# Hand-over from the projection phase to the FFN phase: engine order, early gather of group 0, table windows and waits on the sync queue

A Trainium2 kernel in raw Bass, reviewed for correctness before it was run.

## The reference

~~~python
import numpy as np
import jax
import jax.numpy as jnp
def _softmax(x, axis=-1):
    return jax.nn.softmax(x, axis=axis)
def _gelu(x):
    return jax.nn.gelu(x, approximate=True)
def _silu(x):
    return jax.nn.silu(x)
def _sigmoid(x):
    return jax.nn.sigmoid(x)
def _layernorm(x, axis=-1, eps=1e-05):
    m = jnp.mean(x, axis=axis, keepdims=True)
    v = jnp.var(x, axis=axis, keepdims=True)
    return (x - m) / jnp.sqrt(v + eps)
def _scatter_add(tgt, idx, src, axis=0):
    return tgt.at[idx].add(src)
def _segment_sum(src, seg, n):
    return jax.ops.segment_sum(src, seg, n)
kernel_name = 'mk_xattn_ffn_d1_seqx_r2_d386d2'
def setup_inputs(seed: int=0):
    np.random.seed(seed)
    _w = jnp.asarray
    def _rec_inputs():
        import jax
        import jax.numpy as jnp
        _rk = jax.random.key(seed)
        x = -0.0003929 + 0.9999 * jax.random.normal(jax.random.fold_in(_rk, 1), (1, 4096, 512), jnp.float32)
        _lenS = 4096 - jax.random.randint(jax.random.fold_in(_rk, 7), (1,), 0, max(1, 4096 // 4) + 1, jnp.int32)
        _lenS2 = 3202 - jax.random.randint(jax.random.fold_in(_rk, 8), (1,), 0, max(1, 3202 // 4) + 1, jnp.int32)
        _ctx_2048P = jax.random.normal(jax.random.fold_in(_rk, 11), (1, 16, 1024), jnp.float32)
        _ctx_2048c = jax.random.dirichlet(jax.random.fold_in(_rk, 511), 0.3 * jnp.ones((16,), jnp.float32), (1, 3202))
        _ctx_2048t = jnp.einsum('bsk,bkd->bsd', _ctx_2048c, _ctx_2048P)
        _ctx_2048t = _ctx_2048t * jax.lax.rsqrt(jnp.mean(jnp.square(_ctx_2048t)) + 1e-12) * 0.953939
        ctx_2048 = 4.13588e-05 + 0.999923 * (_ctx_2048t + 0.3 * jax.random.normal(jax.random.fold_in(_rk, 611), (1, 3202, 1024), jnp.float32))
        _validS = jnp.arange(4096)[None, :] < _lenS[:, None]
        _validS2 = jnp.arange(3202)[None, :] < _lenS2[:, None]
        _causal = jnp.tril(jnp.ones((4096, 4096), dtype=bool))
        mask_BxS2_if0 = jnp.where(jnp.ones((1, 3202), dtype=bool), 4, 0).astype(jnp.int32)
        return (x, ctx_2048, mask_BxS2_if0)
    x, ctx_2048, mask_BxS2_if0 = _rec_inputs()
    def _L0_xattn_setup():
        import jax, jax.numpy as jnp
        import numpy as np
        B, L, P = (4, 2048, 512)
        D_MODEL = 512
        D_GLOBAL = 1024
        HEADDIM = 32
        EPSILON = 0.001
        RMS_EPS = 1e-05
        def rmsnorm(x, g, eps=RMS_EPS):
            var = jnp.mean(jnp.square(x), axis=-1, keepdims=True)
            return x * jax.lax.rsqrt(var + eps) * g
        def _hnet_depool(h, h_patch_full, patch_lens):
            h_patch = h_patch_full[..., :D_MODEL]
            bsz, plen = (h_patch.shape[0], h_patch.shape[1])
            seqlen = h.shape[1]
            logp = jnp.full((bsz, plen), -EPSILON, dtype=jnp.float32)
            bidx = jnp.cumsum(patch_lens, axis=1) - 1
            boundary_mask = jnp.zeros((bsz, seqlen), dtype=jnp.int32)
            boundary_mask = boundary_mask.at[jnp.arange(bsz)[:, None], bidx].set(1)
            dt = (-jnp.log(-jnp.expm1(logp))).astype(h_patch.dtype)
            x = h_patch / dt[..., None]
            n_heads = D_MODEL // HEADDIM
            A = -jnp.ones((n_heads,), dtype=jnp.float32)
            bcoef = jnp.exp(logp).astype(h_patch.dtype)
            x4 = x.reshape(bsz, plen, n_heads, HEADDIM)
            a = jnp.exp(dt[:, :, None] * A[None, None, :])
            u = (dt * bcoef)[:, :, None, None] * x4
            a_b = jnp.broadcast_to(a[..., None], u.shape)
            def comb(lft, rgt):
                aL, uL = lft
                aR, uR = rgt
                return (aL * aR, uL * aR + uR)
            _, s = jax.lax.associative_scan(comb, (a_b, u), axis=1)
            depool = s.reshape(bsz, plen, D_MODEL)
            plug = jnp.clip(jnp.cumsum(boundary_mask, axis=1) - 1, 0, plen - 1)
            depool_out = depool[jnp.arange(bsz)[:, None], plug]
            return depool_out + h
        key = jax.random.key(seed)
        k1, k2, k3, k4 = jax.random.split(key, 4)
        embeds = jax.random.normal(k1, (B, L, D_MODEL), dtype=jnp.float32)
        patch_embeds = jax.random.normal(k2, (B, P, D_GLOBAL), dtype=jnp.float32)
        patch_lens = jnp.full((B, P), L // P, dtype=jnp.int64)
        W_in = jax.random.normal(k3, (D_MODEL, D_MODEL), dtype=jnp.float32) * 0.02
        b_in = jnp.zeros((D_MODEL,), dtype=jnp.float32)
        g_res = jnp.ones((D_MODEL,), dtype=jnp.float32)
        g_init = jnp.ones((D_GLOBAL,), dtype=jnp.float32)
        return {'embeds': embeds, 'patch_embeds': patch_embeds, 'patch_lens': patch_lens, 'W_in': W_in, 'b_in': b_in, 'g_res': g_res, 'g_init': g_init}
    _L0_xattn_all = _L0_xattn_setup()
    _L0_xattn_in = {k: v for k, v in _L0_xattn_all.items() if k in ('W_in', 'b_in', 'g_res', 'g_init')}
    del _L0_xattn_all
    def _L0_ffn_setup():
        import jax, jax.numpy as jnp
        import numpy as np
        N_EMBD = 512
        N_STATE = 2048
        key = jax.random.key(seed)
        k_x, k_w1, k_b1, k_w2, k_b2 = jax.random.split(key, 5)
        x = jax.random.normal(k_x, (4, 1024, N_EMBD), dtype=jnp.float32)
        w1 = jax.random.normal(k_w1, (N_EMBD, N_STATE), dtype=jnp.float32) * (1.0 / np.sqrt(N_EMBD))
        b1 = jax.random.normal(k_b1, (N_STATE,), dtype=jnp.float32) * 0.02
        w2 = jax.random.normal(k_w2, (N_STATE, N_EMBD), dtype=jnp.float32) * (1.0 / np.sqrt(N_STATE))
        b2 = jax.random.normal(k_b2, (N_EMBD,), dtype=jnp.float32) * 0.02
        return {'x': x, 'w1': w1, 'b1': b1, 'w2': w2, 'b2': b2}
    _L0_ffn_all = _L0_ffn_setup()
    _L0_ffn_in = {k: v for k, v in _L0_ffn_all.items() if k in ('w1', 'b1', 'w2', 'b2')}
    del _L0_ffn_all
    return {'x': x, 'ctx_2048': ctx_2048, 'mask_BxS2_if0': mask_BxS2_if0, 'L0_xattn_W_in': _L0_xattn_in['W_in'], 'L0_xattn_b_in': _L0_xattn_in['b_in'], 'L0_xattn_g_res': _L0_xattn_in['g_res'], 'L0_xattn_g_init': _L0_xattn_in['g_init'], 'L0_ffn_w1': _L0_ffn_in['w1'], 'L0_ffn_b1': _L0_ffn_in['b1'], 'L0_ffn_w2': _L0_ffn_in['w2'], 'L0_ffn_b2': _L0_ffn_in['b2']}
def reference(x, ctx_2048, mask_BxS2_if0, L0_xattn_W_in, L0_xattn_b_in, L0_xattn_g_res, L0_xattn_g_init, L0_ffn_w1, L0_ffn_b1, L0_ffn_w2, L0_ffn_b2):
    import jax
    import jax.numpy as jnp
    def _L0_xattn_ref(embeds, patch_embeds, patch_lens, W_in, b_in, g_res, g_init):
        import jax, jax.numpy as jnp
        import numpy as np
        B, L, P = (4, 2048, 512)
        D_MODEL = 512
        D_GLOBAL = 1024
        HEADDIM = 32
        EPSILON = 0.001
        RMS_EPS = 1e-05
        def rmsnorm(x, g, eps=RMS_EPS):
            var = jnp.mean(jnp.square(x), axis=-1, keepdims=True)
            return x * jax.lax.rsqrt(var + eps) * g
        def _hnet_depool(h, h_patch_full, patch_lens):
            h_patch = h_patch_full[..., :D_MODEL]
            bsz, plen = (h_patch.shape[0], h_patch.shape[1])
            seqlen = h.shape[1]
            logp = jnp.full((bsz, plen), -EPSILON, dtype=jnp.float32)
            bidx = jnp.cumsum(patch_lens, axis=1) - 1
            boundary_mask = jnp.zeros((bsz, seqlen), dtype=jnp.int32)
            boundary_mask = boundary_mask.at[jnp.arange(bsz)[:, None], bidx].set(1)
            dt = (-jnp.log(-jnp.expm1(logp))).astype(h_patch.dtype)
            x = h_patch / dt[..., None]
            n_heads = D_MODEL // HEADDIM
            A = -jnp.ones((n_heads,), dtype=jnp.float32)
            bcoef = jnp.exp(logp).astype(h_patch.dtype)
            x4 = x.reshape(bsz, plen, n_heads, HEADDIM)
            a = jnp.exp(dt[:, :, None] * A[None, None, :])
            u = (dt * bcoef)[:, :, None, None] * x4
            a_b = jnp.broadcast_to(a[..., None], u.shape)
            def comb(lft, rgt):
                aL, uL = lft
                aR, uR = rgt
                return (aL * aR, uL * aR + uR)
            _, s = jax.lax.associative_scan(comb, (a_b, u), axis=1)
            depool = s.reshape(bsz, plen, D_MODEL)
            plug = jnp.clip(jnp.cumsum(boundary_mask, axis=1) - 1, 0, plen - 1)
            depool_out = depool[jnp.arange(bsz)[:, None], plug]
            return depool_out + h
        h = rmsnorm(embeds, g_res)
        h = jnp.einsum('bld,ed->ble', h, W_in) + b_in
        h_patch = rmsnorm(patch_embeds, g_init)
        return _hnet_depool(h, h_patch, patch_lens)
    def _L0_ffn_ref(x, w1, b1, w2, b2):
        import jax, jax.numpy as jnp
        import numpy as np
        N_EMBD = 512
        N_STATE = 2048
        h = jax.nn.gelu(jnp.einsum('bse,eh->bsh', x, w1) + b1, approximate=False)
        return jnp.einsum('bsh,he->bse', h, w2) + b2
    x = x + _L0_xattn_ref(_layernorm(x, axis=-1), ctx_2048, mask_BxS2_if0, L0_xattn_W_in, L0_xattn_b_in, L0_xattn_g_res, L0_xattn_g_init)
    x = x + _L0_ffn_ref(_layernorm(x, axis=-1), L0_ffn_w1, L0_ffn_b1, L0_ffn_w2, L0_ffn_b2)
    return x
_drawn_inputs = setup_inputs
def setup_inputs(seed=0):
    import zlib
    import numpy as np
    out = dict(_drawn_inputs(seed))
    spreads = {'L0_xattn_b_in': (0.0, 0.1), 'L0_xattn_g_res': (1.0, 0.2), 'L0_xattn_g_init': (1.0, 0.2)}
    factors = {'L0_ffn_b1': 6.752, 'L0_ffn_b2': 4.808}
    for name, (base, spread) in spreads.items():
        noise = np.random.default_rng([zlib.crc32(name.encode()), seed]).standard_normal(out[name].shape)
        drawn = base * np.exp(spread * noise) if base else spread * noise
        out[name] = jnp.asarray(drawn.astype(out[name].dtype))
    for name, factor in factors.items():
        out[name] = (out[name] * factor).astype(out[name].dtype)
    return out
~~~

## The kernel before

This version deadlocked:

~~~text
DeadlockException: Deadlock detected!
simulate(): machine quiescent with 5 timeline(s) still parked — deadlock:
  core 0 I-1449: parked on SemWait { wait: SyncWait { sync_type: semaphore, id: 148, ant_name: Some("h_used"), wait_mode: sem_ge_imm, wait_value: Some(32), wait_reg: None }, receive_overhead_ns: 4 }
  core 0 I-2494: parked on SemWait { wait: SyncWait { sync_type: semaphore, id: 144, ant_name: Some("n_ready"), wait_mode: sem_ge_imm, wait_value: Some(33), wait_reg: None }, receive_overhead_ns: 12 }
  core 0 I-350: parked on SemWait { wait: SyncWait { sync_type: semaphore, id: 149, ant_name: Some("acc_read"), wait_mode: sem_ge_imm, wait_value: Some(32), wait_reg: None }, receive_overhead_ns: 0 }
  core 0 I-4531: parked on SemWait { wait: SyncWait { sync_type: semaphore, id: 148, ant_name: Some("h_used"), wait_mode: sem_ge_imm, wait_value: Some(32), wait_reg: None }, receive_overhead_ns: 11 }
  core 0 I-880: parked on SemWait { wait: SyncWait { sync_type: semaphore, id: 161, ant_name: Some("mv_b_ready"), wait_mode: sem_ge_imm, wait_value: Some(4), wait_reg: None }, receive_overhead_ns: 8 }
  Core 0: PE waits for DVE, DVE waits for PE.
  The program has branches, so an instruction said to be still to come may never run.
[cut]
~~~

Parts that the change does not touch are left out, as marked.

~~~python
import math
from contextlib import ExitStack
import concourse.bass as bass
from concourse import mybir
ALU = mybir.AluOpType
ACT = mybir.ActivationFunctionType
F32 = mybir.dt.float32
F32R = mybir.dt.float32r
BF16 = mybir.dt.bfloat16
I32 = mybir.dt.int32
U32 = mybir.dt.uint32
P = 128
S, D, HID = 4096, 512, 2048
CTX, DG = 3202, 1024
TI = 4
GR = P * TI
NG = S // GR
NT = S // P
K = D // P
M = HID // P
PT = 8
NPAIR = NT // PT
R = 4
BLK = P * R
HIST = 16
HP = HIST // R
NB = 7
STEP = BLK - HIST
START1 = CTX - BLK - STEP * (NB - 2)
FIRST_ROWS = START1 + HIST
MJ = 26
WCH = 8
WC = 2048
LN_EPS = 1e-5
RMS_EPS = 1e-5
A = -math.expm1(-0.001)
B_COEF = math.exp(-0.001)
CREDIT = 2
# ... lines 39 to 41 left out
class Tally:
    def __init__(self, sem):
        self.sem, self.n, self.base = sem, 0, 0
    def inc(self, ins):
        ins.then_inc(self.sem, 1)
        self.n += 1
        return self.base + self.n
    def looped(self, i, first, per):
        self.entered, self.per = self.n, per
        self.base = (i - first) * per
    def left(self, turns):
        assert self.n - self.entered == self.per, (self.n - self.entered, self.per)
        self.base = 0
        self.n = self.entered + turns * self.per
def xattn_ffn(nc, x, ctx, mask, w_in, b_in, g_res, g_init, w1, b1, w2, b2, out):
# ... lines 57 to 63 left out
    x1_dram = nc.dram_tensor("x1_part", [NG, P, TI, D], F32, kind="Internal").ap()
    table = nc.dram_tensor("scan_table", [CTX, D], F32, kind="Internal").ap()
    es = ExitStack()
    with es:
        def sb(name, shape, dt=F32):
            return es.enter_context(nc.sbuf_tensor(name, shape, dt))
        def sem(name):
            return es.enter_context(nc.semaphore(name))
        HEAD = 2 * WCH * WC * 4
        KB = 1024
        SLAB = HEAD + (16 + 8 + 8 + 8 + 4 + 2 + 4 + 4 + 8 + 4 + 2 + 2) * KB
        slab = sb("slab", [P, SLAB // 4])
        at = [nc.sbuf_base - SLAB]
        def place(name, shape, dt=F32, size=0, offset=None):
            where = at[0] if offset is None else offset
            t = nc.alloc_sbuf_tensor_at(name, shape, dt, offset=where)
# ... lines 80 to 164 left out
        def bank(name):
            return es.enter_context(nc.psum_tensor(name, [P, 512], F32))
# ... lines 167 to 172 left out
        xa_loaded = [sem(f"xa_loaded{i}") for i in range(PT)]
        xb_stored = [sem(f"xb_stored{i}") for i in range(2)]
        w_loaded = [sem(f"w_loaded{i}") for i in range(WCH)]
        cl_loaded = sem("cl_loaded")
        ch_loaded = [sem(f"ch_loaded{i}") for i in range(2)]
        table_stored = sem("table_stored")
        x_next_loaded = sem("x_next_loaded")
        gathered = [sem(f"gathered{i}") for i in range(2)]
        out_stored = sem("out_stored")
        consts_made = sem("consts_made")
        mask_cleared = sem("mask_cleared")
        tot_ready = sem("tot_ready")
        tot_summed = sem("tot_summed")
# ... lines 186 to 188 left out
        cnt_summed = sem("cnt_summed")
        plug_ready = sem("plug_ready")
        band_ready = sem("band_ready")
        win_t = sem("win_t")
        win_hi_done = sem("win_hi_done")
# ... lines 194 to 200 left out
        h_used = sem("h_used")
        acc_read = sem("acc_read")
        w_hi_done = sem("w_hi_done")
        w_lo_done = sem("w_lo_done")
        w_late = sem("w_late")
        sq_done = sem("sq_done")
        rc_ready = sem("rc_ready")
        scaled = sem("scaled")
        l3_ready = sem("l3_ready")
        carried = sem("carried")
        block_ready = sem("block_ready")
        idx_ready = sem("idx_ready")
        x1_ready = sem("x1_ready")
        mv_b_ready = sem("mv_b_ready")
        rb_ready = sem("rb_ready")
        x_cur_ready = sem("x_cur_ready")
        ffn1_done = sem("ffn1_done")
        gelu_done = sem("gelu_done")
        h_split = sem("h_split")
        act_self = sem("act_self")
        dve_self = sem("dve_self")
        pool_self = sem("pool_self")
        block = es.enter_context(nc.Block())
        def block_start(b):
            return START1 + STEP * (b - 1)
        @block.sync
        def _(sp):
            sp.wait_ge(mask_cleared, 1)
            full = CTX // MJ
            sp.dma_start(mask_i[0:full, :], mask_v[0:full * MJ].rearrange("(p j) -> p j", j=MJ)).then_inc(mask_loaded, 16)
            sp.dma_start(mask_i[full:full + 1, 0:CTX - full * MJ],
                         mask_v[full * MJ:CTX].rearrange("(p j) -> p j", p=1)).then_inc(mask_loaded, 16)
            sp.dma_start(xa[:, 0, :], x_v[0, :, 0, :]).then_inc(xa_loaded[0], 16)
            sp.dma_start(win_raw[:], win_v).then_inc(win_loaded, 16)
            for t in range(1, PT - 1):
                sp.dma_start(xa[:, t, :], x_v[t // TI, :, t % TI, :]).then_inc(xa_loaded[t], 16)
            def load_low_half(b, first_row):
                if not isinstance(b, int) or b >= 1:
                    sp.wait_ge(table_stored, 16 * b + 16)
                rows = ctx_v[bass.ds(first_row, BLK), :].rearrange("(p j) d -> p j d", j=R)
                sp.dma_start(cl[:], rows[:, :, 0:D]).then_inc(cl_loaded, 16)
            def load_high_half(b, first_row, j):
                if j >= 2:
                    sp.wait_ge(sq_done, R * b + j - 1)
                rows = ctx_v[bass.ds(first_row, BLK), :].rearrange("(p j) d -> p j d", j=R)
                sp.dma_start(ch[:, j % 2, :], rows[:, j, D:DG]).then_inc(ch_loaded[j % 2], 16)
            def store_block(b, first_row):
                sp.wait_ge(block_ready, b + 1)
                if isinstance(b, int) and b == 0:
                    whole = FIRST_ROWS // R
                    sp.dma_start(table[0:whole * R, :].rearrange("(p j) d -> p j d", j=R),
                                 cl[0:whole, :, :]).then_inc(table_stored, 16)
                    sp.dma_start(table[whole * R:FIRST_ROWS, :].rearrange("(p j) d -> p j d", p=1),
                                 cl[whole:whole + 1, 0:FIRST_ROWS - whole * R, :]).then_inc(table_stored, 16)
                else:
                    sp.dma_start(table[bass.ds(first_row + HIST, STEP), :].rearrange("(p j) d -> p j d", j=R),
                                 cl[HP:P, :, :]).then_inc(table_stored, 16)
            def pair(h, first_row, last=False):
                for t in range(PT):
                    n = PT * h + t
                    if t == 0:
                        load_low_half(h, first_row)
                        load_high_half(h, first_row, 0)
                        load_high_half(h, first_row, 1)
                    if t in (1, 2):
                        load_high_half(h, first_row, t + 1)
                    if not (isinstance(h, int) and n == 0):
                        sp.wait_ge(acc_read, n)
                        v = (t - 1) % PT
                        g = 2 * h + (t - 1) // TI
                        sp.dma_start(x1_dram[g, :, v % TI, :], xb[:, v % 2, :]).then_inc(xb_stored[v % 2], 16)
                    if not last or t == 0:
                        u = (t + PT - 1) % PT
                        g = 2 * h + (t + PT - 1) // TI
                        sp.dma_start(xa[:, u, :], x_v[g, :, u % TI, :]).then_inc(xa_loaded[u], 16)
                    if t == PT - 1:
                        store_block(h, first_row)
                    if last and t == 1:
                        sp.wait_ge(xb_stored[0], 16 * 2)
                        sp.wait_ge(xb_stored[1], 16 * 2)
                        sp.wait_ge(plug_ready, 1)
                        sp.wait_ge(band_ready, 1)
                        sp.dma_start(x_next[:], x1_dram[0, :, :, :]).then_inc(x_next_loaded, 16)
            pair(0, 0)
            with sp.Fori(1, NPAIR - 1) as h:
                pair(h, block_start(h))
            pair(NPAIR - 1, block_start(NPAIR - 1), last=True)
            sp.wait_ge(acc_read, NT)
            sp.dma_start(x1_dram[NG - 1, :, TI - 1, :], xb[:, 1, :]).then_inc(xb_stored[1], 16)
            for s in xb_stored:
                sp.wait_ge(s, 16 * NT // 2)
            def group(g, scan, prep):
                if prep:
                    sp.wait_ge(x_cur_ready, g + 1)
                    sp.dma_start(x_next[:], x1_dram[g + 1, :, :, :]).then_inc(x_next_loaded, 16)
                if scan:
                    b = NPAIR + g
                    first_row = block_start(b)
                    load_low_half(b, first_row)
                    for j in range(R):
                        load_high_half(b, first_row, j)
                    store_block(b, first_row)
                for i in range(TI):
                    sp.wait_ge(acc_read, NT + TI * g + i + 1)
                    sp.dma_start(out_v[g, :, i, :], x_cur[:, i, :]).then_inc(out_stored, 16)
            with sp.Fori(0, NB - NPAIR) as g:
                group(g, True, True)
            with sp.Fori(NB - NPAIR, NG - 1) as g:
                group(g, False, True)
            group(NG - 1, False, False)
            sp.wait_ge(out_stored, 16 * TI * NG)
            sp.wait_ge(table_stored, 16 * (NB + 1))
        @block.gpsimd
        def _(pool):
            own = Tally(pool_self)
            def step(ins):
                wait_apart(pool, pool_self, own.inc(ins))
            pool.memset(ident[:], 0.0).then_inc(pool_self, 1)
            pool.memset(tri[:], 1.0).then_inc(pool_self, 1)
            pool.memset(band[:], 0.0).then_inc(pool_self, 1)
            own.n = 3
            pool.wait_ge(pool_self, 3)
            pool.affine_select(out=ident[:], in_=ident[:], compare_op=ALU.not_equal, fill=1.0, base=0,
                               pattern=[[-1, P]], channel_multiplier=1).then_inc(consts_made, 1)
            pool.affine_select(out=tri[:], in_=tri[:], compare_op=ALU.is_gt, fill=0.0, base=0,
                               pattern=[[1, P]], channel_multiplier=-1).then_inc(consts_made, 1)
            pool.memset(ones[:], 1.0).then_inc(consts_made, 1)
            pool.iota(iota_p[:], [[1, P]], base=0, channel_multiplier=0,
                      allow_small_or_imprecise_dtypes=True).then_inc(consts_made, 1)
            pool.memset(neg_half[:], -0.5).then_inc(pool_self, 1)
            own.n += 1
            for q in range(HP):
                step(pool.affine_select(out=band[:], in_=band[:], compare_op=ALU.not_equal, fill=A ** (R * q),
# ... lines 334 to 337 left out
                step(pool.tensor_scalar(va_a[:, t:t + 1], mv_a[:, t, 1:2], 1.0 + RMS_EPS, LN_EPS * RMS_EPS,
                                        ALU.mult, ALU.add))
                pool.tensor_tensor(ra[:, t:t + 1], va_a[:, t:t + 1], neg_half[:, 0:1], ALU.pow).then_inc(ra_ready, 1)
            def low_weights(c):
                pool.wait_ge(w_hi_done, c + 1)
                pool.tensor_tensor(w_lo[:, c, :], w_raw[:, c, :], w_hi[:, c, :].bitcast(F32),
                                   ALU.subtract).then_inc(w_lo_done, 1)
            def context_scale(b):
                pool.wait_ge(sq_done, R * b + R)
                step(pool.tensor_tensor(ss[:], ss_h[:], ss_l[:], ALU.add))
                step(pool.tensor_scalar(ss[:], ss[:], 1.0 / DG, RMS_EPS, ALU.mult, ALU.add))
                step(pool.tensor_tensor(rc[:], ss[:], neg_half[:], ALU.pow))
                pool.tensor_scalar(rc[:], rc[:], B_COEF, 1.0, ALU.mult, ALU.mult).then_inc(rc_ready, 1)
            def gather_indices(g):
                step(pool.tensor_copy(idx[:], plug[:, bass.ds(TI * g, TI)]))
            def gather(g, i, stored):
                wait_apart(pool, table_stored, stored)
                pool.indirect_dma_start(dep[:, i % 2, :], None, table, bass.IndirectOffsetOnAxis(
                    ap=idx[:, i:i + 1].bitcast(U32), axis=0)).then_inc(gathered[i % 2], 16)
            def add_context(g, i):
                pool.wait_ge(gathered[i % 2], 16 * (2 * g + i // 2 + 1))
                step(pool.tensor_tensor(dep[:, i % 2, :], dep[:, i % 2, :], g_init_b[:], ALU.mult))
                step(pool.tensor_tensor(dep[:, i % 2, :], dep[:, i % 2, :], b_in_b[:], ALU.add))
                ins = pool.tensor_tensor(x_next[:, i, :], x_next[:, i, :], dep[:, i % 2, :], ALU.add)
                ins.then_inc(x1_ready, 1)
                wait_apart(pool, x1_ready, TI * g + i + 1)
            def group_scale(g):
                wait_apart(pool, mv_b_ready, TI * (g + 1))
                step(pool.tensor_scalar(va_b[:], mv_b[:, :, 1], LN_EPS, 1.0, ALU.add, ALU.mult))
                pool.tensor_tensor(rb[:], va_b[:], neg_half[:], ALU.pow).then_inc(rb_ready, 1)
            def prepare(g, stored):
                gather_indices(g)
                for i in range(2):
                    gather(g, i, stored)
                pool.wait_ge(x_next_loaded, 16 * (g + 1))
                for i in range(TI):
                    add_context(g, i)
                    if i < 2:
                        gather(g, i + 2, stored)
            def pair(h, last=False):
                for t in range(PT):
                    n = PT * h + t
                    if not last or t + 2 < PT:
                        tile_scale(n + 2, (t + 2) % PT)
                    if t == 3 and not last:
                        low_weights(2 * h)
                    if t == 6 and not last:
                        low_weights(2 * h + 1)
                    if t == 4:
                        context_scale(h)
                    if last and t == 5:
                        pool.wait_ge(small_loaded, 16 * 5)
                        pool.wait_ge(plug_ready, 1)
                        prepare(0, 16 * 4)
                if last:
                    group_scale(0)
            tile_scale(0, 0)
            tile_scale(1, 1)
            pair(0)
            with pool.Fori(1, NPAIR - 1) as h:
                own.looped(h, 1, 16 // 2 + 3)
                pair(h)
            own.left(NPAIR - 2)
            pair(NPAIR - 1, last=True)
            pool.wait_ge(acc_read, NT)
            for c in (6, 7):
                pool.wait_ge(w_loaded[c], 16)
                step(pool.tensor_copy(w_hi[:, c, :], w_raw[:, c, :]))
                pool.tensor_tensor(w_lo[:, c, :], w_raw[:, c, :], w_hi[:, c, :].bitcast(F32),
                                   ALU.subtract).then_inc(w_late, 1)
            for s in xb_stored:
                pool.wait_ge(s, 16 * NT // 2)
            def group(g, scan, prep):
                pool.wait_ge(n_ready, NT + TI * (g + 1))
                if not isinstance(g, int) or g > 0:
                    pool.wait_ge(out_stored, 16 * TI * g + 1 if isinstance(g, int) else 16 * TI * g)
                pool.tensor_tensor(x_cur[:], x_next[:], b2_b[:].unsqueeze(1).to_broadcast([P, TI, D]),
                                   ALU.add).then_inc(x_cur_ready, 1)
                if scan:
                    context_scale(NPAIR + g)
                if prep:
                    prepare(g + 1, 16 * (g + 4) if scan else 16 * (NB + 1))
                    group_scale(g + 1)
            with pool.Fori(0, NB - NPAIR) as g:
                own.looped(g, 0, 3 + 1 + 2 * TI + 1)
                group(g, True, True)
            own.left(NB - NPAIR)
            with pool.Fori(NB - NPAIR, NG - 1) as g:
                own.looped(g, NB - NPAIR, 1 + 2 * TI + 1)
                group(g, False, True)
            own.left(NG - 1 - (NB - NPAIR))
            group(NG - 1, False, False)
        @block.scalar
        def _(act):
            own = Tally(act_self)
            act.dma_start(g_res_c[:], g_res.rearrange("(k p) -> p k", p=P),
                          allow_slow_non_contiguous=True).then_inc(small_loaded, 16)
            for c in range(WCH):
                v = w_raw[:, c, :]
                if c < 4:
                    act.dma_start(v, w1_v[c, :, :]).then_inc(w_loaded[c], 16)
                else:
                    act.dma_start(v.rearrange("p (m n) -> p m n", m=4), w2_v[c - 4, :, :, :]).then_inc(w_loaded[c], 16)
                if c == 0:
# ... lines 442 to 450 left out
            def tile_high(n, t):
                act.wait_ge(t_done, n + 1)
                if not isinstance(n, int) or n >= 2:
                    act.wait_ge(h_used, n - 1)
                act.activation(h_hi[:, t % 2, :], t_bank[t % 2][:], ACT.Copy).then_inc(t_hi, 1)
            def squares(b, j):
                act.wait_ge(ch_loaded[j % 2], 16 * (2 * b + j // 2 + 1))
                v = own.inc(act.activation(ch[:, j % 2, :], ch[:, j % 2, :], ACT.Square, accum_out=ss_h[:, j:j + 1]))
                act.wait_ge(act_self, v)
                if j == 0:
                    act.wait_ge(cl_loaded, 16 * (b + 1))
                act.activation(ch[:, j % 2, :], cl[:, j, :], ACT.Square, accum_out=ss_l[:, j:j + 1]).then_inc(sq_done, 1)
            def scale_rows(b):
                act.wait_ge(rc_ready, b + 1)
                for j in range(R):
                    act.activation(cl[:, j, :], cl[:, j, :], ACT.Copy, scale=rc[:, j:j + 1]).then_inc(scaled, 1)
            def pair(h, last=False):
                for t in range(PT):
                    n = PT * h + t
# ... lines 470 to 472 left out
                    if t == 5:
                        scale_rows(h)
                    if t in (2, 5) and not last:
                        half = t // 4
                        if not isinstance(h, int):
                            act.wait_ge(counted, 1)
                        act.wait_ge(w_lo_done, 2 * h + half) if not isinstance(h, int) else None
                        c = 2 * h + half
                        if isinstance(h, int):
                            act.wait_ge(w_loaded[c], 16)
                        act.activation(w_hi[:, c, :], w_raw[:, c, :], ACT.Copy).then_inc(w_hi_done, 1)
# ... lines 484 to 492 left out
            def transposed_high(g, i):
                act.wait_ge(t_done, NT + TI * g + i + 1)
                act.activation(xt_hi[:, :, i * P:(i + 1) * P], t_bank[i % 2][:].rearrange("p (k r) -> p k r", k=K),
                               ACT.Copy).then_inc(t_hi, 1)
            act.wait_ge(h_used, NT)
            for i in range(TI):
                transposed_high(0, i)
            def group(g, scan, prep):
                for m in range(M):
                    act.wait_ge(ffn1_done, M * g + m + 1)
                    act.wait_ge(h_used, NT + M * g + m - 1)
                    act.activation(h_hi[:, m % 2, :], h_bank[m % 2][:], ACT.Gelu, bias=b1_c[:, m:m + 1])
                    if not isinstance(g, int) or m > 0 or g > 0:
# ... lines 506 to 514 left out
            with act.Fori(0, NB - NPAIR) as g:
                own.looped(g, 0, R)
                group(g, True, True)
            own.left(NB - NPAIR)
            with act.Fori(NB - NPAIR, NG - 1) as g:
                group(g, False, True)
            group(NG - 1, False, False)
        @block.tensor
        def _(pe):
# ... lines 524 to 531 left out
            def transpose_first(n, t):
                pe.wait_ge(n_ready, n + 1)
                if not isinstance(n, int) or n >= 2:
                    pe.wait_ge(t_lo, n - 1)
                for k in range(K):
# ... lines 537 to 542 left out
            def project(n, t):
                pe.wait_ge(t_lo, n + 1)
                if not isinstance(n, int) or n >= TI:
                    pe.wait_ge(acc_read, n - TI + 1)
                for k in range(K):
                    c = slice(k * P, (k + 1) * P)
# ... lines 549 to 556 left out
            for j in range(MJ):
                ins = nc.tensor.matmul(h_bank[0][:, 0:NT], oh_p[:, j, :], oh_q[:, j, :], start=(j == 0), stop=(j == MJ - 1))
            ins.then_inc(counted, 1)
            pe.wait_ge(cnt_ready, 1)
            nc.tensor.matmul(h_bank[1][:, 0:NG], tri[:], row_tot[:], start=True, stop=True)
            nc.tensor.matmul(h_bank[1][:, 64:64 + NG], ones[:], row_tot[:], start=True, stop=True).then_inc(cnt_summed, 1)
            pe.wait_ge(win_lo_done, K)
            pe.wait_ge(win_hi_done, K)
            pe.wait_ge(band_ready, 1)
            def transpose_second(g, i):
                pe.wait_ge(n_ready, NT + TI * g + i + 1)
                pe.wait_ge(t_lo, NT + TI * g + i - 1)
                for k in range(K):
                    ins = nc.tensor.transpose(t_bank[i % 2][:, k * P:(k + 1) * P], n_rows[:, i, k * P:(k + 1) * P], ident[:])
                ins.then_inc(t_done, 1)
            def pair(h, last=False):
                for t in range(PT):
                    n = PT * h + t
                    if not last or t + 1 < PT:
                        transpose_first(n + 1, (t + 1) % PT)
                    elif last:
                        transpose_second(0, 0)
                    project(n, t)
                    if t == 6:
                        carry(h, h_bank[0][:])
            pair(0)
            with pe.Fori(1, NPAIR - 1) as h:
                pair(h)
            pair(NPAIR - 1, last=True)
            for i in range(1, TI):
                transpose_second(0, i)
            pe.wait_ge(w_lo_done, 6)
            pe.wait_ge(w_hi_done, 6)
            def ffn1(g, m):
                pe.wait_ge(gelu_done, M * g + m + 1)
                if m == 0:
                    pe.wait_ge(t_hi, NT + TI * (g + 1))
                    pe.wait_ge(t_lo, NT + TI * (g + 1))
                for k in range(K):
                    c = slice(m * P, (m + 1) * P)
                    ins = split_product(h_bank[m % 2][:], w_hi[:, k, c], w_lo[:, k, c], xt_hi[:, k, :], xt_lo[:, k, :],
                                        k == 0, k == K - 1)
                ins.then_inc(ffn1_done, 1)
            def ffn2(g, m):
                pe.wait_ge(h_split, M * g + m + 1)
                if m == 0:
                    pe.wait_ge(acc_read, NT + TI * g)
                if m == 8:
                    pe.wait_ge(w_late, 2)
# ... lines 606 to 610 left out
                ins.then_inc(h_used, 1)
            def group(g, scan, prep):
                for m in range(M):
                    ffn1(g, m)
                    if m == M - 1 and prep:
                        transpose_second(g + 1, 0)
                        transpose_second(g + 1, 1)
                    if m > 0:
                        ffn2(g, m - 1)
                    if scan and m == 10:
                        carry(NPAIR + g, t_bank[0][:])
                if prep:
                    transpose_second(g + 1, 2)
                    transpose_second(g + 1, 3)
                ffn2(g, M - 1)
            with pe.Fori(0, NB - NPAIR) as g:
                group(g, True, True)
            with pe.Fori(NB - NPAIR, NG - 1) as g:
                group(g, False, True)
            group(NG - 1, False, False)
        @block.vector
        def _(dve):
            own = Tally(dve_self)
            def step(ins):
                dve.wait_ge(dve_self, own.inc(ins))
            dve.memset(mask_i[:], 0).then_inc(mask_cleared, 1)
            step(dve.memset(one_row[:], 1.0))
            def tile_stats(h, t):
                dve.wait_ge(xa_loaded[t], 16 * h + 16)
                wait_apart(dve, dve_self, own.inc(dve.bn_stats(st_a[:, t, :], xa[:, t, :])))
                dve.bn_aggr(mv_a[:, t, :], st_a[:, t, :]).then_inc(mv_a_ready, 1)
            def tile_norm(h, t):
# ... lines 643 to 648 left out
            def tile_low(h, t):
                n = PT * h + t
                dve.wait_ge(t_hi, n + 1)
                dve.tensor_tensor(h_lo[:, t % 2, :], t_bank[t % 2][:], h_hi[:, t % 2, :].bitcast(F32),
                                  ALU.subtract).then_inc(t_lo, 1)
            def tile_add(h, t):
                n = PT * h + t
                dve.wait_ge(h_used, n + 1)
                if not isinstance(n, int) or n >= 2:
                    dve.wait_ge(xb_stored[t % 2], 16 * (PT // 2 * h + t // 2))
                dve.tensor_tensor(xb[:, t % 2, :], acc[t % TI][:], xa[:, t, :], ALU.add).then_inc(acc_read, 1)
            def scan_rows(b):
                dve.wait_ge(scaled, R * b + R)
# ... lines 662 to 665 left out
            def add_carry(b, src):
                dve.wait_ge(carried, b + 1)
                dve.wait_ge(l3_ready, b + 1)
                for j in range(R):
                    ins = dve.scalar_tensor_tensor(cl[:, j, :], src, A ** (j + 1), cl[:, j, :], ALU.mult, ALU.add)
                ins.then_inc(block_ready, 1)
            def bits(out_, in_, a, op0, b=None, op1=None):
                if op1 is None:
                    step(dve.tensor_scalar(out_, in_, a, None, op0))
                else:
                    step(dve.tensor_scalar(out_, in_, a, b, op0, op1))
            LOW = 2047
# ... lines 678 to 714 left out
            step(dve.tensor_tensor(oh_p[:], pos_p[:].unsqueeze(2).to_broadcast([P, MJ, P]),
                                   iota_p[:].unsqueeze(1).to_broadcast([P, MJ, P]), ALU.is_equal))
            dve.tensor_tensor(oh_q[:], pos_q[:].unsqueeze(2).to_broadcast([P, MJ, NT]),
                              iota_p[:, 0:NT].unsqueeze(1).to_broadcast([P, MJ, NT]), ALU.is_equal).then_inc(onehots, 1)
            tile_stats(0, 1)
            dve.wait_ge(small_loaded, 16 * 5)
# ... lines 721 to 725 left out
            step(dve.tensor_copy(band_hi[:], band[:]))
            dve.tensor_tensor(band_lo[:], band[:], band_hi[:].bitcast(F32), ALU.subtract).then_inc(band_ready, 1)
            dve.wait_ge(counted, 1)
            step(dve.tensor_scalar(cnt[:].rearrange("p g i -> p (g i)"), h_bank[0][:, 0:NT], 1.0, None, ALU.min))
            for i in range(1, TI):
                step(dve.tensor_tensor(cnt[:, :, i], cnt[:, :, i], cnt[:, :, i - 1], ALU.add))
            dve.tensor_copy(row_tot[:], cnt[:, :, TI - 1]).then_inc(cnt_ready, 1)
            dve.wait_ge(cnt_summed, 1)
            step(dve.tensor_copy(grp[:], h_bank[1][:, 64:64 + NG]))
            step(dve.tensor_tensor_scan(fa[:, 0:NG], one_row[:, 0:NG], grp[:], -1.0, ALU.mult, ALU.add))
            step(dve.tensor_tensor(fa[:, 0:NG], fa[:, 0:NG], grp[:], ALU.subtract))
            step(dve.tensor_tensor(fa[:, 0:NG], fa[:, 0:NG], h_bank[1][:, 0:NG], ALU.add))
            step(dve.tensor_tensor(plug_f[:], cnt[:], fa[:, 0:NG].unsqueeze(2).to_broadcast([P, NG, TI]), ALU.add))
            dve.tensor_scalar(plug[:], plug_f[:].rearrange("p g i -> p (g i)"), 0.0, None, ALU.max).then_inc(plug_ready, 1)
            def second_stats(g, i):
                dve.wait_ge(x1_ready, TI * g + i + 1)
                wait_apart(dve, dve_self, own.inc(dve.bn_stats(st_b[:, i, :], x_next[:, i, :])))
                dve.bn_aggr(mv_b[:, i, :], st_b[:, i, :]).then_inc(mv_b_ready, 1)
            def second_norm(g, i):
                dve.wait_ge(mv_b_ready, TI * (g + 1))
                dve.wait_ge(rb_ready, g + 1)
                if not isinstance(g, int) or g > 0:
                    dve.wait_ge(t_done, NT + TI * g)
                dve.tensor_scalar(n_rows[:, i, :], x_next[:, i, :], mv_b[:, i, 0:1], rb[:, i:i + 1],
                                  ALU.subtract, ALU.mult).then_inc(n_ready, 1)
            def transposed_low(g, i):
                dve.wait_ge(t_hi, NT + TI * g + i + 1)
                dve.tensor_tensor(xt_lo[:, :, i * P:(i + 1) * P], t_bank[i % 2][:].rearrange("p (k r) -> p k r", k=K),
                                  xt_hi[:, :, i * P:(i + 1) * P].bitcast(F32), ALU.subtract).then_inc(t_lo, 1)
            def pair(h, last=False):
                for t in range(PT):
                    n = PT * h + t
                    if not (isinstance(h, int) and n == 0):
                        tile_low(h, t)
                    if not last or t + 1 < PT:
                        tile_norm(h + (t + 1) // PT, (t + 1) % PT)
                    if not last or t + 2 < PT:
                        tile_stats(h + (t + 2) // PT, (t + 2) % PT)
                    if not (isinstance(h, int) and n == 0):
                        tile_add(h + (t - 1) // PT if t else h - 1, (t - 1) % PT)
                    if t == 6:
                        scan_rows(h)
                    if t == 7:
                        add_carry(h, h_bank[0][:])
            tile_low(0, 0)
            pair(0)
            with dve.Fori(1, NPAIR - 1) as h:
                own.looped(h, 1, PT + R)
                pair(h)
            own.left(NPAIR - 2)
            pair(NPAIR - 1, last=True)
            tile_add(NPAIR - 1, PT - 1)
            for i in range(TI):
                second_stats(0, i)
            for i in range(TI):
                second_norm(0, i)
            dve.wait_ge(h_used, NT)
            for i in range(TI):
                transposed_low(0, i)
            def group(g, scan, prep):
                for m in range(M):
                    dve.wait_ge(gelu_done, CREDIT + M * g + m + 1)
                    dve.wait_ge(h_used, NT + M * g + m - 1)
                    dve.tensor_tensor(h_lo[:, m % 2, :], g_f32[:], h_hi[:, m % 2, :].bitcast(F32),
                                      ALU.subtract).then_inc(h_split, 1)
                    if scan and m == 8:
                        scan_rows(NPAIR + g)
                    if scan and m == 11:
                        add_carry(NPAIR + g, t_bank[0][:])
                    if prep and m in (9, 10):
                        for i in (2 * (m - 9), 2 * (m - 9) + 1):
                            second_stats(g + 1, i)
                    if prep and m in (12, 13):
                        for i in (2 * (m - 12), 2 * (m - 12) + 1):
                            second_norm(g + 1, i)
                if prep:
                    for i in range(TI):
                        transposed_low(g + 1, i)
                dve.wait_ge(h_used, NT + M * (g + 1))
                dve.wait_ge(x_cur_ready, g + 1)
                for i in range(TI):
                    dve.tensor_tensor(x_cur[:, i, :], acc[i][:], x_cur[:, i, :], ALU.add).then_inc(acc_read, 1)
            with dve.Fori(0, NB - NPAIR) as g:
                own.looped(g, 0, R + TI)
                group(g, True, True)
            own.left(NB - NPAIR)
            with dve.Fori(NB - NPAIR, NG - 1) as g:
                own.looped(g, NB - NPAIR, TI)
                group(g, False, True)
            own.left(NG - 1 - (NB - NPAIR))
            group(NG - 1, False, False)
_INS = ['x', 'ctx_2048', 'mask_BxS2_if0', 'L0_xattn_W_in', 'L0_xattn_b_in', 'L0_xattn_g_res', 'L0_xattn_g_init',
        'L0_ffn_w1', 'L0_ffn_b1', 'L0_ffn_w2', 'L0_ffn_b2']
_OUTS = [((1, S, D), 'float32')]
def kernel(**inputs):
    import numpy as _np
    import concourse.bacc as _bacc
    from concourse import mybir as _mybir
    from concourse.bass_utils import run_bass_kernel_spmd as _run
    nc = _bacc.Bacc("TRN2", target_bir_lowering=False, num_devices=1)
    arrays, args = {}, []
    for name in _INS:
        a = _np.ascontiguousarray(inputs[name])
        arrays[f"in_{name}_dram"] = a
        args.append(nc.dram_tensor(f"in_{name}_dram", a.shape, _mybir.dt.from_np(a.dtype), kind="ExternalInput").ap())
    for i, (shape, dtype) in enumerate(_OUTS):
        dt = _mybir.dt.from_np(_np.dtype(dtype))
        args.append(nc.dram_tensor(f"out_{i}_dram", shape, dt, kind="ExternalOutput").ap())
# ... lines 834 to 837 left out
~~~

## The change

The version reorders the end of the last tile pair so that the tensor and vector engines no longer wait on each other when the FFN phase starts. All four second transposes follow the last projection, and the second statistics and normalisation of group 0 come before the last tile's residual add. The group 0 load, gathers and context adds start earlier in the last pair, so they overlap the remaining tiles. Each gather names only the table rows already stored, which makes the three scan groups on the pool queue a Python loop, and every wait on the sync queue becomes a standalone one.

~~~diff
--- before.py
+++ after.py
@@ -224,9 +224,9 @@
         def block_start(b):
             return START1 + STEP * (b - 1)
         @block.sync
         def _(sp):
-            sp.wait_ge(mask_cleared, 1)
+            wait_apart(sp, mask_cleared, 1)
             full = CTX // MJ
             sp.dma_start(mask_i[0:full, :], mask_v[0:full * MJ].rearrange("(p j) -> p j", j=MJ)).then_inc(mask_loaded, 16)
             sp.dma_start(mask_i[full:full + 1, 0:CTX - full * MJ],
                          mask_v[full * MJ:CTX].rearrange("(p j) -> p j", p=1)).then_inc(mask_loaded, 16)
@@ -235,18 +235,18 @@
             for t in range(1, PT - 1):
                 sp.dma_start(xa[:, t, :], x_v[t // TI, :, t % TI, :]).then_inc(xa_loaded[t], 16)
             def load_low_half(b, first_row):
                 if not isinstance(b, int) or b >= 1:
-                    sp.wait_ge(table_stored, 16 * b + 16)
+                    wait_apart(sp, table_stored, 16 * b + 16)
                 rows = ctx_v[bass.ds(first_row, BLK), :].rearrange("(p j) d -> p j d", j=R)
                 sp.dma_start(cl[:], rows[:, :, 0:D]).then_inc(cl_loaded, 16)
             def load_high_half(b, first_row, j):
                 if j >= 2:
-                    sp.wait_ge(sq_done, R * b + j - 1)
+                    wait_apart(sp, sq_done, R * b + j - 1)
                 rows = ctx_v[bass.ds(first_row, BLK), :].rearrange("(p j) d -> p j d", j=R)
                 sp.dma_start(ch[:, j % 2, :], rows[:, j, D:DG]).then_inc(ch_loaded[j % 2], 16)
             def store_block(b, first_row):
-                sp.wait_ge(block_ready, b + 1)
+                wait_apart(sp, block_ready, b + 1)
                 if isinstance(b, int) and b == 0:
                     whole = FIRST_ROWS // R
                     sp.dma_start(table[0:whole * R, :].rearrange("(p j) d -> p j d", j=R),
                                  cl[0:whole, :, :]).then_inc(table_stored, 16)
@@ -264,9 +264,9 @@
                         load_high_half(h, first_row, 1)
                     if t in (1, 2):
                         load_high_half(h, first_row, t + 1)
                     if not (isinstance(h, int) and n == 0):
-                        sp.wait_ge(acc_read, n)
+                        wait_apart(sp, acc_read, n)
                         v = (t - 1) % PT
                         g = 2 * h + (t - 1) // TI
                         sp.dma_start(x1_dram[g, :, v % TI, :], xb[:, v % 2, :]).then_inc(xb_stored[v % 2], 16)
                     if not last or t == 0:
@@ -274,25 +274,25 @@
                         g = 2 * h + (t + PT - 1) // TI
                         sp.dma_start(xa[:, u, :], x_v[g, :, u % TI, :]).then_inc(xa_loaded[u], 16)
                     if t == PT - 1:
                         store_block(h, first_row)
-                    if last and t == 1:
-                        sp.wait_ge(xb_stored[0], 16 * 2)
-                        sp.wait_ge(xb_stored[1], 16 * 2)
-                        sp.wait_ge(plug_ready, 1)
-                        sp.wait_ge(band_ready, 1)
+                    if last and t == 0:
+                        wait_apart(sp, xb_stored[0], 16 * 2)
+                        wait_apart(sp, xb_stored[1], 16 * 2)
+                        wait_apart(sp, plug_ready, 1)
+                        wait_apart(sp, band_ready, 1)
                         sp.dma_start(x_next[:], x1_dram[0, :, :, :]).then_inc(x_next_loaded, 16)
             pair(0, 0)
             with sp.Fori(1, NPAIR - 1) as h:
                 pair(h, block_start(h))
             pair(NPAIR - 1, block_start(NPAIR - 1), last=True)
-            sp.wait_ge(acc_read, NT)
+            wait_apart(sp, acc_read, NT)
             sp.dma_start(x1_dram[NG - 1, :, TI - 1, :], xb[:, 1, :]).then_inc(xb_stored[1], 16)
             for s in xb_stored:
-                sp.wait_ge(s, 16 * NT // 2)
+                wait_apart(sp, s, 16 * NT // 2)
             def group(g, scan, prep):
                 if prep:
-                    sp.wait_ge(x_cur_ready, g + 1)
+                    wait_apart(sp, x_cur_ready, g + 1)
                     sp.dma_start(x_next[:], x1_dram[g + 1, :, :, :]).then_inc(x_next_loaded, 16)
                 if scan:
                     b = NPAIR + g
                     first_row = block_start(b)
@@ -300,17 +300,17 @@
                     for j in range(R):
                         load_high_half(b, first_row, j)
                     store_block(b, first_row)
                 for i in range(TI):
-                    sp.wait_ge(acc_read, NT + TI * g + i + 1)
+                    wait_apart(sp, acc_read, NT + TI * g + i + 1)
                     sp.dma_start(out_v[g, :, i, :], x_cur[:, i, :]).then_inc(out_stored, 16)
             with sp.Fori(0, NB - NPAIR) as g:
                 group(g, True, True)
             with sp.Fori(NB - NPAIR, NG - 1) as g:
                 group(g, False, True)
             group(NG - 1, False, False)
-            sp.wait_ge(out_stored, 16 * TI * NG)
-            sp.wait_ge(table_stored, 16 * (NB + 1))
+            wait_apart(sp, out_stored, 16 * TI * NG)
+            wait_apart(sp, table_stored, 16 * (NB + 1))
         @block.gpsimd
         def _(pool):
             own = Tally(pool_self)
             def step(ins):
@@ -349,11 +349,12 @@
                 step(pool.tensor_tensor(rc[:], ss[:], neg_half[:], ALU.pow))
                 pool.tensor_scalar(rc[:], rc[:], B_COEF, 1.0, ALU.mult, ALU.mult).then_inc(rc_ready, 1)
             def gather_indices(g):
                 step(pool.tensor_copy(idx[:], plug[:, bass.ds(TI * g, TI)]))
-            def gather(g, i, stored):
-                wait_apart(pool, table_stored, stored)
-                pool.indirect_dma_start(dep[:, i % 2, :], None, table, bass.IndirectOffsetOnAxis(
+            def gather(g, i, blocks):
+                wait_apart(pool, table_stored, 16 * (blocks + 1))
+                rows = table[0:block_start(blocks - 1) + BLK, :]
+                pool.indirect_dma_start(dep[:, i % 2, :], None, rows, bass.IndirectOffsetOnAxis(
                     ap=idx[:, i:i + 1].bitcast(U32), axis=0)).then_inc(gathered[i % 2], 16)
             def add_context(g, i):
                 pool.wait_ge(gathered[i % 2], 16 * (2 * g + i // 2 + 1))
                 step(pool.tensor_tensor(dep[:, i % 2, :], dep[:, i % 2, :], g_init_b[:], ALU.mult))
@@ -364,17 +365,17 @@
             def group_scale(g):
                 wait_apart(pool, mv_b_ready, TI * (g + 1))
                 step(pool.tensor_scalar(va_b[:], mv_b[:, :, 1], LN_EPS, 1.0, ALU.add, ALU.mult))
                 pool.tensor_tensor(rb[:], va_b[:], neg_half[:], ALU.pow).then_inc(rb_ready, 1)
-            def prepare(g, stored):
+            def prepare(g, blocks):
                 gather_indices(g)
                 for i in range(2):
-                    gather(g, i, stored)
+                    gather(g, i, blocks)
                 pool.wait_ge(x_next_loaded, 16 * (g + 1))
                 for i in range(TI):
                     add_context(g, i)
                     if i < 2:
-                        gather(g, i + 2, stored)
+                        gather(g, i + 2, blocks)
             def pair(h, last=False):
                 for t in range(PT):
                     n = PT * h + t
                     if not last or t + 2 < PT:
@@ -384,12 +385,21 @@
                     if t == 6 and not last:
                         low_weights(2 * h + 1)
                     if t == 4:
                         context_scale(h)
-                    if last and t == 5:
+                    if last and t == 1:
                         pool.wait_ge(small_loaded, 16 * 5)
                         pool.wait_ge(plug_ready, 1)
-                        prepare(0, 16 * 4)
+                        gather_indices(0)
+                        for i in (0, 1):
+                            gather(0, i, 3)
+                    if last and t in (3, 5):
+                        if t == 3:
+                            pool.wait_ge(x_next_loaded, 16)
+                        for i in (t - 3, t - 2):
+                            add_context(0, i)
+                            if t == 3:
+                                gather(0, i + 2, 3)
                 if last:
                     group_scale(0)
             tile_scale(0, 0)
             tile_scale(1, 1)
@@ -409,20 +419,18 @@
                 pool.wait_ge(s, 16 * NT // 2)
             def group(g, scan, prep):
                 pool.wait_ge(n_ready, NT + TI * (g + 1))
                 if not isinstance(g, int) or g > 0:
-                    pool.wait_ge(out_stored, 16 * TI * g + 1 if isinstance(g, int) else 16 * TI * g)
+                    pool.wait_ge(out_stored, 16 * TI * g)
                 pool.tensor_tensor(x_cur[:], x_next[:], b2_b[:].unsqueeze(1).to_broadcast([P, TI, D]),
                                    ALU.add).then_inc(x_cur_ready, 1)
                 if scan:
                     context_scale(NPAIR + g)
                 if prep:
-                    prepare(g + 1, 16 * (g + 4) if scan else 16 * (NB + 1))
+                    prepare(g + 1, g + 3 if scan else NB)
                     group_scale(g + 1)
-            with pool.Fori(0, NB - NPAIR) as g:
-                own.looped(g, 0, 3 + 1 + 2 * TI + 1)
+            for g in range(NB - NPAIR):
                 group(g, True, True)
-            own.left(NB - NPAIR)
             with pool.Fori(NB - NPAIR, NG - 1) as g:
                 own.looped(g, NB - NPAIR, 1 + 2 * TI + 1)
                 group(g, False, True)
             own.left(NG - 1 - (NB - NPAIR))
@@ -573,18 +581,16 @@
                 for t in range(PT):
                     n = PT * h + t
                     if not last or t + 1 < PT:
                         transpose_first(n + 1, (t + 1) % PT)
-                    elif last:
-                        transpose_second(0, 0)
                     project(n, t)
                     if t == 6:
                         carry(h, h_bank[0][:])
             pair(0)
             with pe.Fori(1, NPAIR - 1) as h:
                 pair(h)
             pair(NPAIR - 1, last=True)
-            for i in range(1, TI):
+            for i in range(TI):
                 transpose_second(0, i)
             pe.wait_ge(w_lo_done, 6)
             pe.wait_ge(w_hi_done, 6)
             def ffn1(g, m):
@@ -766,20 +772,21 @@
                     if t == 6:
                         scan_rows(h)
                     if t == 7:
                         add_carry(h, h_bank[0][:])
+                    if last and t >= PT - 2:
+                        second_stats(0, 2 * (t - PT + 2))
+                        second_stats(0, 2 * (t - PT + 2) + 1)
             tile_low(0, 0)
             pair(0)
             with dve.Fori(1, NPAIR - 1) as h:
                 own.looped(h, 1, PT + R)
                 pair(h)
             own.left(NPAIR - 2)
             pair(NPAIR - 1, last=True)
-            tile_add(NPAIR - 1, PT - 1)
-            for i in range(TI):
-                second_stats(0, i)
             for i in range(TI):
                 second_norm(0, i)
+            tile_add(NPAIR - 1, PT - 1)
             dve.wait_ge(h_used, NT)
             for i in range(TI):
                 transposed_low(0, i)
             def group(g, scan, prep):
~~~

## The check

The check is the build for the chip, then a run in the instruction-level simulator with its race detector on. The run must end, and the outputs must be finite and agree with the reference within bounds. The ways it can end:

A. it passes
B. a data race: two accesses to the same memory (SBUF, PSUM or DRAM) that nothing orders, a PSUM bank conflict among them
C. a semaphore race: a wait that different increments can meet, or an increment or clear that is not ordered with a wait and can change what the wait sees
D. deadlock or hang: instructions wait on each other for ever, whether the build finds the cycle, the simulator stops, or the run times out
E. NaN or inf turns up in an output or on the way
F. wrong values: finite, but they differ from the reference by more than the check allows
G. a read of memory that was never written or still holds another tile's data, or an access out of bounds
H. the build refuses the kernel: no space, an operand or instruction that the hardware rules do not allow, or a check of the builder such as low-precision accumulation
I. the chip stops the program with an error

## The review, before the run

**The old cycle.** PE held `transpose_second(0, 0)` (`n_ready` ≥ 33) ahead of `project(31)`. DVE held `tile_add(3, 7)` (`h_used` ≥ 32) ahead of `second_norm`. Now PE runs `project(31)` first; it needs `t_lo` ≥ 32 and `acc_read` ≥ 28, both produced inside the pair. DVE runs `second_norm(0, i)` before `tile_add(3, 7)`. The cycle is gone.

**New waits in the last pair.**
- Pool at t=1 needs `table_stored` ≥ 16·4 = 64. Block 0 gives 32 and blocks 1 and 2 give 16 each, all from earlier pairs.
- Pool at t=3 needs `x_next_loaded` ≥ 16. SP issues that load at t=0, after `acc_read` ≥ 24.
- DVE at t=6 needs `x1_ready` ≥ 2, from pool t=3. DVE at t=7 needs 4, from pool t=5, behind `tile_scale(31)` (DVE stats at t=5) and `context_scale(3)` (`sq_done` ≥ 16).
- `group_scale(0)` needs `mv_b_ready` ≥ 4, which DVE reaches at t=7. `rb_ready` then releases `second_norm`. No loop back.
- `tile_add(3, 7)` needs `xb_stored[1]` ≥ 240. Tile 29 is the fifteenth odd store, issued at SP t=6.

**`n_rows`.** `second_norm(0, i)` has no `t_done` wait and no longer follows `h_used` ≥ 32. `tile_low(3, 7)` already waited for `t_hi` ≥ 32, which ACT signals after `t_done` ≥ 32, so `transpose_first(31)` has finished reading. This is not safe if `n_rows` shares bytes with something `project(31)` reads. The placement is not shown.

**PSUM.** `transpose_second(0, 0)` writes `t_bank[0]` after `t_lo` ≥ 31, and i=1 after 32. `tile_add(3, 7)` reads `acc[3]`, another bank. `ffn1(0, 0)` waits for `t_lo` ≥ 36, later in DVE order than `add_carry(3)` reading `h_bank[0]`.

**Table windows.** `block_start(blocks - 1) + BLK` gives 1218, 1714, 2210 and 3202 for 3, 4, 5 and 7 blocks. Blocks 3, 4 and 5 store from rows 1218, 1714 and 2210, so stores in flight are disjoint from the gathers. Groups 0 to 3 need at most indices 511, 1023, 1535 and 2047, all inside. With a mask of fours the largest index is 1023.

**`table_stored` as a counter.** `load_low_half(b)` waits for all earlier stores, so later stores cannot stand in for earlier ones.

**`xb_stored` ≥ 32.** Store n+2 follows `tile_add`, which waits for store n, so one store per semaphore is in flight. Tiles 0 to 3 are in DRAM.

**`dep`, `idx`.** Each gather into a used slot follows `wait_apart(pool, x1_ready, …)`. `idx` is rewritten after all four `gathered` waits.

**Pool tallies.** Unrolled groups count plainly. The remaining loop has 1 + 8 + 1 = 10 steps, as declared. DVE's four extra `second_stats` fall outside any loop.

**`out_stored`.** The wait is now 16·4·g, 448 for g=7. The old `+ 1` would have needed a store that depends on this very group.

**FFN groups.** DVE m=8 needs `scaled`, m=9 and 10 need `x1_ready`, and m=11 needs PE's `carry` at m=10. PE's transposes at m=15 need the norms of m=12. SP stores the block before the outputs, and pool asks only for older blocks. No cycle is visible.

**`x_next`, `x_cur`.** SP reloads `x_next` after `x_cur_ready`, which follows `n_ready`. Pool rewrites `x_cur` after `out_stored`. Both are ordered.

**Numerics.** The arithmetic is unchanged. The combined LN+RMS scale and the context scan agree with the reference.

**Least trusted.** The overlays at the phase boundary (`n_rows`, `x_next`, `dep`), whose offsets are hidden, written earlier than before. Next come the FFN phase, which the previous run never reached, and the unseen source of the two `CREDIT` increments of `gelu_done`.

Chances: A 54%, B 15%, C 7%, D 9%, E 2%, F 6%, G 3%, H 3%, I 1%.

Forecast: A.

## The result

The version passed the check.

## Why

**The old cycle.** In the run before, PE stood in `transpose_second(0, 0)`, placed ahead of `project(31, 7)` in the last pair. DVE stood in `tile_add(NPAIR - 1, PT - 1)`, placed ahead of `second_norm(0, i)`. PE waited for `n_ready` 33, which only DVE's later norm gives. DVE waited for `h_used` 32, which by the count comes from PE's later projection of tile 31. The message agrees: "PE waits for DVE, DVE waits for PE."

Two edits cut it. `for i in range(TI):` puts all four second transposes after the last projection, and `second_norm(0, i)` now precedes `tile_add`. `project(31, 7)` needs `t_lo` 32 and `acc_read` 28, both raised inside DVE's pair. Either move, the norms taken with their statistics, cuts the printed pair of waits; neither was run alone.

**The moved statistics.** Pool now does `add_context` for rows 0 and 1 at t=3 and rows 2 and 3 at t=5. DVE asks for them at t=6 and t=7. Pool's t=5 stands behind `tile_scale(31, 7)`, whose statistics DVE makes at t=5. Had DVE asked for rows 2 and 3 ahead of that `tile_stats`, the two queues would have held each other (not run).

**A second stop behind the first.** The old wait was `16 * TI * g + 1 if isinstance(g, int)`. At g=7, pool would have waited for 449. Only 448 can arrive before group 7's own output stores. Those follow DVE's final adds, which wait for `x_cur_ready` 8, raised after pool's wait. Unrolling the scan groups makes g=1 and g=2 integers too, so keeping the `+ 1` would have stopped pool at g=1, on 65 against 64. The earlier run never reached this place, so the stop rests on the code alone.

**Gather windows.** `table[0:block_start(blocks - 1) + BLK, :]` ends at row 1218, 1714, 2210 or 3202 for 3, 4, 5 or 7 blocks. Blocks 3, 4 and 5 start storing at exactly 1218, 1714 and 2210, so no store still to come touches a gather's window. The wait `16 * (blocks + 1)` counts block 0 twice, as `store_block` does with its two DMAs. With `16 * blocks`, block 2 could still be landing in rows 722 to 1217 while a gather names them. SP also waits for `16 * b + 16` before loading block b, so no later store can stand in for an earlier one.

**PSUM at the phase change.** `transpose_second(0, 0)` waits for `t_lo` 31, so `tile_low` of tile 30 has left bank 0; i=1 waits for 32. `ffn1(0, 0)` waits for `t_lo` 36, later in DVE order than `add_carry(3, …)` reading `h_bank[0]`.

**Early load of `x_next`.** At t=0 SP has passed `acc_read` 24. `tile_add` of tiles 22 and 23 had waited for 176 on their `xb_stored` semaphores, so the rows of group 0 were long in DRAM.

**Tallies.** Pool's remaining loop has 1 + 8 + 1 = 10 steps, as declared. DVE's four extra statistics lie outside every loop.

**Not settled.** The slab offsets are left out, so safety of the earlier writes to `dep`, `x_next` and `n_rows` rests on the pass. The `CREDIT` increments are left out as well. Whether the `wait_apart` edits on the sync queue, or the narrowed table view, were needed is not shown: no run has the rest of the change without them.

## On a chip

The pass does not show that ScalarE's Gelu gives the same numbers on a chip, where, as the Trainium skill's "ScalarE: Activation LUTs" states, it is a piecewise cubic built to an error budget. Whether the simulator evaluates that same table is not shown. It also leaves open how the queues interleave under the chip's real timing; no chip run is shown.

## The review in hindsight

The review was right. The deciding step was to place each wait in its queue: "Now PE runs `project(31)` first", checked against what that projection needs, and then the main new waits of the last pair traced to an earlier producer. It also worked out that the old `out_stored` wait depended on its own group, a second stop which the earlier run had not reached. The window arithmetic, with store starts falling exactly on window ends, closed the race over `table`, together with the `table_stored` counts.

One real gap: fifteen edited lines turn `sp.wait_ge` into `wait_apart`, and the review gives them no line. The thresholds are the same on both sides of the diff, so comparing them would have closed the counts; the helper's body is left out. The overlays it trusted least could not be closed from the lines printed.

## What to carry to other kernels

When a deadlock is fixed by reordering two queues, list for each moved instruction what it waits for and what stands ahead of the producer in the other queue. Then read on past the old stopping point, because a first deadlock hides any later one, such as a threshold that needs an increment from the waiting trip itself. When a runtime loop becomes a Python loop, look again at every `isinstance(g, int)` branch, since more trips now take it.
